# A change to a kernel

A Trainium2 kernel in Tile. Each change is traced through the code before it is run; then its result is given, and at the end why.

## The inputs

The reference program's inputs, by name, type and shape:

~~~text
x: float32 [8, 256, 256]
ctx_1024: float32 [8, 120, 256]
L0_attn_Wq: float32 [256, 1024]
L0_attn_Wk: float32 [256, 1024]
L0_attn_Wv: float32 [256, 1024]
L0_attn_Wo: float32 [1024, 256]
L0_attn_bo: float32 [256]
L0_xattn_Wq: float32 [256, 256]
L0_xattn_Wk: float32 [256, 256]
L0_xattn_Wv: float32 [256, 256]
L0_xattn_gru_wih: float32 [768, 256]
L0_xattn_gru_whh: float32 [768, 256]
L0_xattn_gru_bih: float32 [768]
L0_xattn_gru_bhh: float32 [768]
L0_xattn_slot_norm_w: float32 [256]
L0_xattn_input_norm_w: float32 [256]
L0_ffn_gate_w: float32 [256, 8]
L0_ffn_gate_b: float32 [8]
L0_ffn_sh_w1: float32 [256, 1024]
L0_ffn_sh_b1: float32 [1024]
L0_ffn_sh_w2: float32 [1024, 256]
L0_ffn_sh_b2: float32 [256]
L0_ffn_ew1: float32 [8, 256, 1024]
L0_ffn_eb1: float32 [8, 1024]
L0_ffn_ew2: float32 [8, 1024, 256]
L0_ffn_eb2: float32 [8, 256]
~~~

## The kernel

This version passes the check below.

~~~python
from contextlib import ExitStack
import concourse.bass as bass
import concourse.tile as tile
from concourse import mybir
from concourse.bass import ds, ts
from concourse.masks import make_identity
from concourse._compat import with_exitstack
F32 = mybir.dt.float32
AF = mybir.ActivationFunctionType
ALU = mybir.AluOpType
AX = mybir.AxisListType
B, S, D = 8, 256, 256
NT = B * S
MC = 120
H, HD = 16, 64
NE, FF = 8, 1024
P = 128
DC = D // P
BLK = 512
NBLK = NT // BLK
NSUB = BLK // P
BPB = BLK // S
NPAIR = H // 2
FC = FF // P
ITERS = 3
LN_EPS = 1e-5
RMS_EPS = 1e-6
ATT_EPS = 1e-6
TOPK_EPS = 1e-9
NEG = -1e9
@with_exitstack
def decoder_kernel(
    ctx: ExitStack,
    tc: tile.TileContext,
    x: bass.AP,
    cx: bass.AP,
    wq: bass.AP,
    wk: bass.AP,
    wv: bass.AP,
    wo: bass.AP,
    xwq: bass.AP,
    xwk: bass.AP,
    xwv: bass.AP,
    wihT: bass.AP,
    whhT: bass.AP,
    gate_w: bass.AP,
    sh_w1: bass.AP,
    sh_w2: bass.AP,
    ew1: bass.AP,
    ew2: bass.AP,
    vecs: bass.AP,
    rows: bass.AP,
    b2: bass.AP,
    out: bass.AP,
):
    nc = tc.nc
    const = ctx.enter_context(tc.tile_pool(name="const", bufs=1))
    act = ctx.enter_context(tc.tile_pool(name="act", bufs=1))
    stat = ctx.enter_context(tc.tile_pool(name="stat", bufs=4))
    wff = ctx.enter_context(tc.tile_pool(name="wff", bufs=2))
    ps_big = ctx.enter_context(tc.tile_pool(name="ps_big", bufs=2, space=bass.MemoryType.PSUM))
    ps_bk = ctx.enter_context(tc.tile_pool(name="ps_bk", bufs=4, space=bass.MemoryType.PSUM))
    def big(name):
        return ps_big.tile([P, 2, 512], F32, tag="big", name=name)
    def bank(name):
        return ps_bk.tile([P, 512], F32, tag="bk", name=name)
    flip = [0]
    def evac(dst, src):
        flip[0] ^= 1
        if flip[0]:
            nc.vector.tensor_copy(dst, src)
        else:
            nc.scalar.copy(dst, src)
    X = [act.tile([P, NSUB, D], F32, tag=f"X{i}", name=f"X{i}") for i in range(NBLK)]
    XT = [act.tile([P, DC, BLK], F32, tag=f"XT{i}", name=f"XT{i}") for i in range(NBLK)]
    def load_x(i):
        nc.sync.dma_start(X[i], x[ts(i, BLK), :].rearrange("(n p) d -> p n d", p=P))
    ident = const.tile([P, P], F32, name="ident")
    make_identity(nc, ident)
    ones = const.tile([P, P], F32, name="ones")
    nc.vector.memset(ones, 1.0)
    eps_ln = const.tile([P, 1], F32, name="eps_ln")
    nc.vector.memset(eps_ln, LN_EPS)
    eps_rms = const.tile([P, 1], F32, name="eps_rms")
    nc.vector.memset(eps_rms, RMS_EPS)
    mask = const.tile([P, 384], F32, name="mask")
    nc.vector.memset(mask, 0.0)
    for c0 in (0, 256):
        nc.gpsimd.affine_select(
            out=mask[:, c0 : c0 + P],
            in_=mask[:, c0 : c0 + P],
            compare_op=ALU.is_ge,
            fill=NEG,
            base=0,
            pattern=[[-1, P]],
            channel_multiplier=1,
        )
    rank = const.tile([P, NE], F32, name="rank")
    nc.gpsimd.iota(
        rank, pattern=[[-1, NE]], base=NE, channel_multiplier=0, allow_small_or_imprecise_dtypes=True
    )
    load_x(0)
    vec_sb = const.tile([P, vecs.shape[1]], F32, name="vec_sb")
    row_sb = const.tile([1, rows.shape[1]], F32, name="row_sb")
    b2_sb = const.tile([NE + 1, D], F32, name="b2_sb")
    gate_sb = const.tile([P, DC, NE], F32, name="gate_sb")
    b1c = vec_sb[:, 0 : (NE + 1) * FC].rearrange("p (e c) -> p e c", c=FC)
    v0 = (NE + 1) * FC
    bih = vec_sb[:, v0 : v0 + 6]
    bhh = vec_sb[:, v0 + 6 : v0 + 12]
    w_slot = vec_sb[:, v0 + 12 : v0 + 14]
    w_inp = vec_sb[:, v0 + 14 : v0 + 16]
    bo_row = row_sb[:, 0:D]
    gb_row = row_sb[:, D : D + NE]
    xwq_sb = const.tile([P, DC, D], F32, name="xwq_sb")
    xwk_sb = const.tile([P, DC, D], F32, name="xwk_sb")
    xwv_sb = const.tile([P, DC, D], F32, name="xwv_sb")
    wih_sb = const.tile([P, DC, 3 * D], F32, name="wih_sb")
    whh_sb = const.tile([P, DC, 3 * D], F32, name="whh_sb")
    def load_stage2():
        for t, w in ((xwk_sb, xwk), (xwq_sb, xwq), (xwv_sb, xwv), (wih_sb, wihT), (whh_sb, whhT), (gate_sb, gate_w)):
            nc.sync.dma_start(t, w.rearrange("(c p) o -> p c o", p=P))
        nc.sync.dma_start(b2_sb, b2)
    def load_expert(e):
        w1, w2 = (sh_w1, sh_w2) if e == NE else (ew1[e], ew2[e])
        w1_sb = wff.tile([P, DC, FF], F32, tag="w1", name=f"w1_{e}")
        w2_sb = wff.tile([P, FC, D], F32, tag="w2", name=f"w2_{e}")
        nc.sync.dma_start(w1_sb, w1.rearrange("(c p) f -> p c f", p=P))
        nc.sync.dma_start(w2_sb, w2.rearrange("(c p) d -> p c d", p=P))
        return w1_sb, w2_sb
    def to_feature_major(i):
        for dc in range(DC):
            pt = bank(f"xt_{i}_{dc}")
            for n in range(NSUB):
                nc.tensor.transpose(pt[:, ts(n, P)], X[i][:, n, ts(dc, P)], ident)
            evac(XT[i][:, dc, :], pt)
    def layernorm(i):
        mv = stat.tile([P, NSUB, 2], F32, tag="mv", name="mv")
        for n in range(NSUB):
            st = stat.tile([P, 6], F32, tag="bnst", name="bnst")
            nc.vector.bn_stats(st, X[i][:, n, :])
            nc.vector.bn_aggr(mv[:, n, :], st)
        rstd = stat.tile([P, NSUB], F32, tag="rstd", name="rstd")
        nc.scalar.activation(rstd, mv[:, :, 1], AF.Sqrt, bias=eps_ln)
        nc.vector.reciprocal(rstd, rstd)
        for n in range(NSUB):
            nc.vector.tensor_scalar(
                X[i][:, n, :], X[i][:, n, :], mv[:, n, 0:1], rstd[:, n : n + 1], ALU.subtract, ALU.mult
            )
    with (
        tc.tile_pool(name="a1", bufs=1) as a1,
        tc.tile_pool(name="a2", bufs=2) as a2,
        tc.tile_pool(name="a4", bufs=4) as a4,
    ):
        wq_sb = a1.tile([P, DC, H * HD], F32, name="wq_sb")
        wk_sb = a1.tile([P, DC, H * HD], F32, name="wk_sb")
        wv_sb = a1.tile([P, DC, H * HD], F32, name="wv_sb")
        wo_sb = a1.tile([P, NPAIR, D], F32, name="wo_sb")
        for t, w in ((wv_sb, wv), (wq_sb, wq), (wk_sb, wk), (wo_sb, wo)):
            nc.sync.dma_start(t, w.rearrange("(c p) o -> p c o", p=P))
        nc.sync.dma_start(row_sb, rows)
        for i in range(1, NBLK):
            load_x(i)
        nc.sync.dma_start(vec_sb, vecs)
        load_stage2()
        for i in range(NBLK):
            to_feature_major(i)
            V = []
            for bi in range(BPB):
                v = a2.tile([P, 2, H * HD], F32, tag="v", name=f"v_{i}_{bi}", bufs=3)
                for j in range(2):
                    pv = big(f"pv_{i}_{bi}_{j}")
                    for hf in range(2):
                        for dc in range(DC):
                            nc.tensor.matmul(
                                pv[:, hf, :],
                                XT[i][:, dc, ts(2 * bi + j, P)],
                                wv_sb[:, dc, ts(hf, 512)],
                                start=dc == 0,
                                stop=dc == DC - 1,
                            )
                    evac(v[:, j, :], pv.rearrange("p a b -> p (a b)"))
                V.append(v)
            OT = [a2.tile([P, NPAIR, S], F32, tag="ot", name=f"ot_{i}_{bi}") for bi in range(BPB)]
            for qd in range(H // 4):
                qT = a2.tile([P, 2, BLK], F32, tag="qT", name=f"qT_{i}_{qd}")
                kT = a2.tile([P, 2, BLK], F32, tag="kT", name=f"kT_{i}_{qd}")
                for t, w in ((qT, wq_sb), (kT, wk_sb)):
                    pq = big(f"pq_{i}_{qd}")
                    for pr in range(2):
                        for dc in range(DC):
                            nc.tensor.matmul(
                                pq[:, pr, :],
                                w[:, dc, ts(2 * qd + pr, P)],
                                XT[i][:, dc, :],
                                start=dc == 0,
                                stop=dc == DC - 1,
                            )
                    if t is qT:
                        nc.scalar.mul(t, pq, HD**-0.5)
                    else:
                        nc.vector.tensor_copy(t, pq)
                for bi in range(BPB):
                    t0 = bi * S
                    sc = a2.tile([P, 4, 384], F32, tag="sc", name=f"sc_{i}_{qd}_{bi}", bufs=3)
                    for pr in range(2):
                        pp = big(f"pp_{i}_{qd}_{bi}_{pr}")
                        for hh in range(2):
                            r = slice(hh * HD, (hh + 1) * HD)
                            nc.tensor.matmul(
                                pp[:, hh, 0:P],
                                qT[r, pr, ds(t0, P)],
                                kT[r, pr, ds(t0, P)],
                                start=True,
                                stop=True,
                            )
                            nc.tensor.matmul(
                                pp[:, hh, P:384],
                                qT[r, pr, ds(t0 + P, P)],
                                kT[r, pr, ds(t0, S)],
                                start=True,
                                stop=True,
                            )
                        nc.vector.tensor_tensor(
                            sc[:, ts(pr, 2), :],
                            pp[:, :, 0:384],
                            mask.unsqueeze(1).to_broadcast([P, 2, 384]),
                            ALU.add,
                        )
                    seg = (slice(0, P), slice(P, 384))
                    nmax = stat.tile([P, 2, 4], F32, tag="nmax", name="nmax")
                    sums = stat.tile([P, 2, 4], F32, tag="sums", name="sums")
                    for t in range(2):
                        nc.vector.tensor_reduce(nmax[:, t, :], sc[:, :, seg[t]], AX.X, ALU.max, negate=True)
                    for h in range(4):
                        for t in range(2):
                            nc.scalar.activation(
                                sc[:, h, seg[t]],
                                sc[:, h, seg[t]],
                                AF.Exp,
                                bias=nmax[:, t, h : h + 1],
                                accum_out=sums[:, t, h : h + 1],
                            )
                    nc.vector.reciprocal(sums, sums)
                    for t in range(2):
                        w = seg[t].stop - seg[t].start
                        nc.gpsimd.tensor_tensor(
                            sc[:, :, seg[t]],
                            sc[:, :, seg[t]],
                            sums[:, t, :].unsqueeze(2).to_broadcast([P, 4, w]),
                            ALU.mult,
                        )
                    po = bank(f"po_{i}_{qd}_{bi}").rearrange("p (a b) -> p a b", b=S)
                    for h in range(4):
                        pt = bank(f"pt_{i}_{qd}_{bi}_{h}")
                        for c in range(3):
                            nc.tensor.transpose(pt[:, ts(c, P)], sc[:, h, ts(c, P)], ident)
                        pT = a4.tile([P, 384], F32, tag="pT", name="pT")
                        evac(pT, pt[:, 0:384])
                        r = slice((h % 2) * HD, (h % 2 + 1) * HD)
                        hc = ts(4 * qd + h, HD)
                        nc.tensor.matmul(
                            po[r, h // 2, 0:S], V[bi][:, 0, hc], pT[:, 0:S], start=True, stop=False
                        )
                        nc.tensor.matmul(
                            po[r, h // 2, P:S], V[bi][:, 1, hc], pT[:, S:384], start=False, stop=True
                        )
                    evac(OT[bi][:, ts(qd, 2), :], po)
            for n2 in range(NSUB // 2):
                py = bank(f"py_{i}_{n2}").rearrange("p (a b) -> p a b", b=D)
                for a in range(2):
                    for pr in range(NPAIR):
                        nc.tensor.matmul(
                            py[:, a, :], OT[n2][:, pr, ts(a, P)], wo_sb[:, pr, :], start=pr == 0, stop=False
                        )
                    nc.tensor.matmul(py[:, a, :], ones[0:1, :], bo_row, start=False, stop=True)
                nc.vector.tensor_tensor(X[i][:, ts(n2, 2), :], py, X[i][:, ts(n2, 2), :], ALU.add)
            layernorm(i)
            to_feature_major(i)
    experts = {NE: load_expert(NE), 0: load_expert(0)}
    with tc.tile_pool(name="b1", bufs=1) as b1, tc.tile_pool(name="b2", bufs=2) as b2p:
        M = b1.tile([P, DC, B, MC], F32, name="M")
        G = b1.tile([MC, B, 3 * D], F32, name="G")
        brz = b1.tile([P, 4], F32, name="brz")
        nc.vector.tensor_tensor(brz, bih[:, 0:4], bhh[:, 0:4], ALU.add)
        with tc.tile_pool(name="bp", bufs=1) as bp:
            c_sb = bp.tile([MC, B, D], F32, name="c_sb")
            nc.sync.dma_start(c_sb, cx.rearrange("b m d -> m b d"))
            csq = bp.tile([MC, B, D], F32, name="csq")
            nc.gpsimd.tensor_tensor(csq, c_sb, c_sb, ALU.mult)
            cr = bp.tile([MC, B], F32, name="cr")
            nc.vector.tensor_reduce(cr, csq, AX.X, ALU.add)
            nc.scalar.activation(cr, cr, AF.Sqrt, bias=eps_rms[:MC], scale=1.0 / D)
            nc.vector.reciprocal(cr, cr)
            nc.gpsimd.tensor_tensor(c_sb, c_sb, cr.unsqueeze(2).to_broadcast([MC, B, D]), ALU.mult)
            pnT = bp.tile([P, DC, B, MC], F32, name="pnT")
            for dc in range(DC):
                for hf in range(2):
                    pt = bank(f"pn_{dc}_{hf}")
                    for k in range(4):
                        nc.tensor.transpose(
                            pt[:, ds(k * MC, MC)], c_sb[:, 4 * hf + k, ts(dc, P)], ident[:MC, :MC]
                        )
                    nc.vector.tensor_scalar(
                        pnT[:, dc, ts(hf, 4), :].rearrange("p b m -> p (b m)"),
                        pt[:, 0 : 4 * MC],
                        w_inp[:, dc : dc + 1],
                        None,
                        ALU.mult,
                    )
            AT = bp.tile([P, DC, D], F32, name="AT")
            C = bp.tile([P, DC, 3 * D], F32, name="C")
            for d in range(DC):
                pa = bank(f"pa_{d}")
                for o in range(DC):
                    nc.tensor.matmul(
                        pa[:, 0:D], xwk_sb[:, o, ts(d, P)], xwq_sb[:, o, :], start=o == 0, stop=o == DC - 1
                    )
                evac(AT[:, d, :], pa[:, 0:D])
                pc = big(f"pc_{d}")
                for hf in range(2):
                    for o in range(DC):
                        nc.tensor.matmul(
                            pc[:, hf, 0:384],
                            xwv_sb[:, o, ts(d, P)],
                            wih_sb[:, o, ts(hf, 384)],
                            start=o == 0,
                            stop=o == DC - 1,
                        )
                evac(C[:, d, :].rearrange("p (a b) -> p a b", a=2), pc[:, :, 0:384])
            for d in range(DC):
                for hf in range(2):
                    pm = bank(f"pm_{d}_{hf}")
                    for o in range(DC):
                        nc.tensor.matmul(
                            pm[:, 0 : 4 * MC],
                            AT[:, o, ts(d, P)],
                            pnT[:, o, ts(hf, 4), :].rearrange("p b m -> p (b m)"),
                            start=o == 0,
                            stop=o == DC - 1,
                        )
                    nc.vector.tensor_scalar(
                        M[:, d, ts(hf, 4), :].rearrange("p b m -> p (b m)"),
                        pm[:, 0 : 4 * MC],
                        w_slot[:, d : d + 1],
                        D**-0.5,
                        ALU.mult,
                        ALU.mult,
                    )
            for b in range(B):
                pg = big(f"pg_{b}")
                for hf in range(2):
                    for o in range(DC):
                        nc.tensor.matmul(
                            pg[:MC, hf, 0:384],
                            pnT[:, o, b, :],
                            C[:, o, ts(hf, 384)],
                            start=o == 0,
                            stop=o == DC - 1,
                        )
                evac(G[:, b, :].rearrange("p (a c) -> p a c", a=2), pg[:MC, :, 0:384])
        def attend(it, i):
            sq = b2p.tile([P, DC, BLK], F32, tag="sq", name=f"sq_{it}_{i}")
            nc.gpsimd.tensor_tensor(sq, XT[i], XT[i], ALU.mult)
            pr = bank(f"pr_{it}_{i}")
            for dc in range(DC):
                nc.tensor.matmul(pr[:MC, :], ones[:, :MC], sq[:, dc, :], start=dc == 0, stop=dc == DC - 1)
            rr = b2p.tile([MC, BLK], F32, tag="rr", name=f"rr_{it}_{i}")
            nc.scalar.activation(rr, pr[:MC, :], AF.Sqrt, bias=eps_rms[:MC], scale=1.0 / D)
            nc.vector.reciprocal(rr, rr)
            pz = bank(f"pz_{it}_{i}")
            for bi in range(BPB):
                for dc in range(DC):
                    nc.tensor.matmul(
                        pz[:MC, ts(bi, S)],
                        M[:, dc, BPB * i + bi, :],
                        XT[i][:, dc, ts(bi, S)],
                        start=dc == 0,
                        stop=dc == DC - 1,
                    )
            at = b2p.tile([MC, BPB, S], F32, tag="at", name=f"at_{it}_{i}", bufs=4)
            atf = at.rearrange("p a b -> p (a b)")
            nc.vector.tensor_tensor(atf, pz[:MC, :], rr, ALU.mult)
            nm = stat.tile([MC, BPB], F32, tag="nm", name="nm")
            sm = stat.tile([MC, BPB], F32, tag="sm", name="sm")
            nc.vector.tensor_reduce(nm, at, AX.X, ALU.max, negate=True)
            for bi in range(BPB):
                nc.scalar.activation(
                    at[:, bi, :], at[:, bi, :], AF.Exp, bias=nm[:, bi : bi + 1], accum_out=sm[:, bi : bi + 1]
                )
            nc.vector.reciprocal(sm, sm)
            nc.gpsimd.tensor_tensor(at, at, sm.unsqueeze(2).to_broadcast([MC, BPB, S]), ALU.mult)
            pd = bank(f"pd_{it}_{i}")
            nc.tensor.matmul(pd[:MC, :], ones[:MC, :MC], atf, start=True, stop=True)
            den = b2p.tile([MC, BLK], F32, tag="rr", name=f"den_{it}_{i}")
            nc.vector.tensor_scalar(den, pd[:MC, :], ATT_EPS, None, ALU.add)
            nc.vector.reciprocal(den, den)
            nc.vector.tensor_tensor(atf, atf, den, ALU.mult)
            return at
        def gru(it, i, at):
            sT = XT[i]
            def gate(g, hidden, given):
                pg = big(f"gate_{it}_{i}_{g}")
                for oc in range(DC):
                    o = ts(DC * g + oc, P)
                    if hidden:
                        for dc in range(DC):
                            nc.tensor.matmul(
                                pg[:, oc, :],
                                whh_sb[:, dc, o],
                                sT[:, dc, :],
                                start=dc == 0,
                                stop=not given and dc == DC - 1,
                            )
                    if given:
                        for bi in range(BPB):
                            nc.tensor.matmul(
                                pg[:, oc, ts(bi, S)],
                                G[:, BPB * i + bi, o],
                                at[:, bi, :],
                                start=not hidden,
                                stop=not hidden or bi == BPB - 1,
                            )
                return pg
            def tmp(tag):
                return b2p.tile([P, DC, BLK], F32, tag=tag, name=f"{tag}_{it}_{i}")
            r, z, n = tmp("r"), tmp("z"), tmp("n")
            p_r = gate(0, True, True)
            for oc in range(DC):
                nc.scalar.activation(r[:, oc, :], p_r[:, oc, :], AF.Sigmoid, bias=brz[:, oc : oc + 1])
            p_h = gate(2, True, False)
            for oc in range(DC):
                nc.vector.scalar_tensor_tensor(
                    n[:, oc, :], p_h[:, oc, :], bhh[:, 4 + oc : 5 + oc], r[:, oc, :], ALU.add, ALU.mult
                )
            p_x = gate(2, False, True)
            nc.vector.tensor_tensor(n, p_x, n, ALU.add)
            p_z = gate(1, True, True)
            for oc in range(DC):
                nc.scalar.activation(z[:, oc, :], p_z[:, oc, :], AF.Sigmoid, bias=brz[:, 2 + oc : 3 + oc])
            for oc in range(DC):
                nc.scalar.activation(n[:, oc, :], n[:, oc, :], AF.Tanh, bias=bih[:, 4 + oc : 5 + oc])
            nc.gpsimd.tensor_tensor(r, sT, n, ALU.subtract)
            nc.gpsimd.tensor_tensor(r, r, z, ALU.mult)
            nc.vector.tensor_tensor(sT, r, n, ALU.add)
        for it in range(ITERS):
            ats = [attend(it, i) for i in range(NBLK)]
            for i in range(NBLK):
                gru(it, i, ats[i])
        for i in range(NBLK):
            for n2 in range(NSUB // 2):
                pt = bank(f"st_{i}_{n2}").rearrange("p (a b) -> p a b", b=D)
                for a in range(2):
                    for dc in range(DC):
                        nc.tensor.transpose(
                            pt[:, a, ts(dc, P)], XT[i][:, dc, ts(2 * n2 + a, P)], ident
                        )
                nc.vector.tensor_tensor(X[i][:, ts(n2, 2), :], pt, X[i][:, ts(n2, 2), :], ALU.add)
            layernorm(i)
            to_feature_major(i)
    with tc.tile_pool(name="f1", bufs=1) as f1, tc.tile_pool(name="f2", bufs=2) as f2:
        W = []
        WT = []
        def route(i):
            shape = [P, NSUB, NE]
            def t(name):
                return f2.tile(shape, F32, tag=name, name=f"{name}_{i}")
            def s(name):
                return f2.tile([P, NSUB], F32, tag=name, name=f"{name}_{i}")
            def wide(a):
                return a.unsqueeze(2).to_broadcast(shape)
            def tt(o, a, b, op):
                nc.vector.tensor_tensor(o, a, b, op)
            pl = bank(f"pl_{i}")[:, 0 : NSUB * NE].rearrange("p (n e) -> p n e", e=NE)
            for n in range(NSUB):
                for dc in range(DC):
                    nc.tensor.matmul(
                        pl[:, n, :], XT[i][:, dc, ts(n, P)], gate_sb[:, dc, :], start=dc == 0, stop=False
                    )
                nc.tensor.matmul(pl[:, n, :], ones[0:1, :], gb_row, start=False, stop=True)
            pb, mx, sm = t("pb"), s("mx"), s("sm")
            nc.vector.tensor_reduce(mx, pl, AX.X, ALU.max)
            tt(pb, pl, wide(mx), ALU.subtract)
            nc.scalar.activation(pb, pb, AF.Exp)
            nc.vector.tensor_reduce(sm, pb, AX.X, ALU.add)
            nc.vector.reciprocal(sm, sm)
            tt(pb, pb, wide(sm), ALU.mult)
            rankb = rank.unsqueeze(1).to_broadcast(shape)
            def best(src, k):
                top, first, hot = s(f"top{k}"), s(f"first{k}"), t(f"hot{k}")
                nc.vector.tensor_reduce(top, src, AX.X, ALU.max)
                tt(hot, src, wide(top), ALU.is_equal)
                tt(hot, hot, rankb, ALU.mult)
                nc.vector.tensor_reduce(first, hot, AX.X, ALU.max)
                tt(hot, hot, wide(first), ALU.is_equal)
                return top, hot
            top1, hot1 = best(pb, 1)
            rest = t("rest")
            nc.vector.scalar_tensor_tensor(rest, hot1, -2.0, pb, ALU.mult, ALU.add)
            top2, hot2 = best(rest, 2)
            den = s("den")
            tt(den, top1, top2, ALU.add)
            nc.vector.tensor_scalar(den, den, TOPK_EPS, None, ALU.add)
            nc.vector.reciprocal(den, den)
            tt(hot1, hot1, hot2, ALU.add)
            tt(hot1, hot1, pb, ALU.mult)
            w = f1.tile([P, NSUB, NE + 1], F32, tag=f"w{i}", name=f"w{i}")
            nc.vector.memset(w, 1.0)
            tt(w[:, :, 0:NE], hot1, wide(den), ALU.mult)
            pw = bank(f"pw_{i}")
            for n in range(NSUB):
                nc.tensor.matmul(pw[: NE + 1, ts(n, P)], w[:, n, :], ident, start=True, stop=True)
            wT = f1.tile([NE + 1, BLK], F32, tag=f"wT{i}", name=f"wT{i}")
            nc.vector.tensor_copy(wT, pw[: NE + 1, :])
            W.append(w)
            WT.append(wT)
        def up(e, i):
            w1_sb = experts[e][0]
            hT = f2.tile([P, FC, BLK], F32, tag="hT", name=f"hT_{e}_{i}")
            for c2 in range(FC // 2):
                ph = big(f"ph_{e}_{i}_{c2}")
                for a in range(2):
                    c = 2 * c2 + a
                    for dc in range(DC):
                        nc.tensor.matmul(
                            ph[:, a, :],
                            w1_sb[:, dc, ts(c, P)],
                            XT[i][:, dc, :],
                            start=dc == 0,
                            stop=dc == DC - 1,
                        )
                    nc.scalar.activation(
                        hT[:, c, :], ph[:, a, :], AF.Gelu_apprx_tanh, bias=b1c[:, e, c : c + 1]
                    )
            return hT
        def down(e, i, hT):
            w2_sb = experts[e][1]
            for n2 in range(NSUB // 2):
                po = bank(f"pf_{e}_{i}_{n2}").rearrange("p (a b) -> p a b", b=D)
                for a in range(2):
                    n = 2 * n2 + a
                    for c in range(FC):
                        nc.tensor.matmul(
                            po[:, a, :],
                            hT[:, c, ts(n, P)],
                            w2_sb[:, c, :],
                            start=c == 0,
                            stop=e != NE and c == FC - 1,
                        )
                    if e == NE:
                        nc.tensor.matmul(po[:, a, :], WT[i][:, ts(n, P)], b2_sb, start=False, stop=True)
                if e == NE:
                    xs = X[i][:, ts(n2, 2), :].rearrange("p a b -> p (a b)")
                    nc.vector.scalar_tensor_tensor(
                        xs, xs, 2.0, po.rearrange("p a b -> p (a b)"), ALU.mult, ALU.add
                    )
                else:
                    for a in range(2):
                        n = 2 * n2 + a
                        nc.vector.scalar_tensor_tensor(
                            X[i][:, n, :], po[:, a, :], W[i][:, n, e : e + 1], X[i][:, n, :], ALU.mult, ALU.add
                        )
            if e == NE - 1:
                layernorm(i)
                nc.sync.dma_start(out[ts(i, BLK), :].rearrange("(n p) d -> p n d", p=P), X[i])
        for i in range(NBLK):
            route(i)
        pending = None
        for e in (NE, *range(NE)):
            if e not in experts:
                experts[e] = load_expert(e)
            for i in range(NBLK):
                hT = up(e, i)
                if pending is not None:
                    down(*pending)
                pending = (e, i, hT)
        down(*pending)
def kernel(**inputs):
    import numpy as _np
    import concourse.bacc as _bacc
    import concourse.tile as _tile
    from concourse import mybir as _mybir
    from concourse.bass_utils import run_bass_kernel_spmd as _run
    a = {k: _np.asarray(v) for k, v in inputs.items()}
    def columns(v):
        return v.reshape(-1, P).T
    b1 = _np.concatenate([a["L0_ffn_eb1"].reshape(-1), a["L0_ffn_sh_b1"]])
    vecs = _np.concatenate(
        [
            columns(v)
            for v in (
                b1,
                a["L0_xattn_gru_bih"],
                a["L0_xattn_gru_bhh"],
                a["L0_xattn_slot_norm_w"],
                a["L0_xattn_input_norm_w"],
            )
        ],
        axis=1,
    )
    rows = _np.concatenate([a["L0_attn_bo"], a["L0_ffn_gate_b"]])[None, :]
    b2 = _np.concatenate([a["L0_ffn_eb2"], a["L0_ffn_sh_b2"][None, :]], axis=0)
    args_np = [
        ("x", a["x"].reshape(NT, D)),
        ("ctx", a["ctx_1024"]),
        ("wq", a["L0_attn_Wq"]),
        ("wk", a["L0_attn_Wk"]),
        ("wv", a["L0_attn_Wv"]),
        ("wo", a["L0_attn_Wo"]),
        ("xwq", a["L0_xattn_Wq"]),
        ("xwk", a["L0_xattn_Wk"]),
        ("xwv", a["L0_xattn_Wv"]),
        ("wihT", a["L0_xattn_gru_wih"].T),
        ("whhT", a["L0_xattn_gru_whh"].T),
        ("gate_w", a["L0_ffn_gate_w"]),
        ("sh_w1", a["L0_ffn_sh_w1"]),
        ("sh_w2", a["L0_ffn_sh_w2"]),
        ("ew1", a["L0_ffn_ew1"]),
        ("ew2", a["L0_ffn_ew2"]),
        ("vecs", vecs),
        ("rows", rows),
        ("b2", b2),
    ]
    nc = _bacc.Bacc("TRN2", target_bir_lowering=False, num_devices=1)
    arrays, args = {}, []
    for name, v in args_np:
        v = _np.ascontiguousarray(v)
        arrays[f"in_{name}_dram"] = v
        args.append(
            nc.dram_tensor(f"in_{name}_dram", v.shape, _mybir.dt.from_np(v.dtype), kind="ExternalInput").ap()
        )
    args.append(nc.dram_tensor("out_0_dram", (NT, D), F32, kind="ExternalOutput").ap())
    with _tile.TileContext(nc) as tc:
        decoder_kernel(tc, *args)
    r = _run(nc, [arrays], core_ids=[0])
    return r.results[0]["out_0_dram"].reshape(B, S, D)
~~~

## The check

Each version is built for the chip and then run in the instruction-level simulator with its race detector on. The run must end, and the outputs must be finite and agree with the reference within bounds. A version can fail by a data race, a semaphore race, a deadlock, NaN or inf, wrong values, a read of memory that it has not written, or a refusal by the build. The simulator fills memory that was never written with NaN and refuses most reads of bytes that still belong to an earlier tile. Tile gives a tile its slot at its first write; tiles of one tag take their slots in the order in which the code first writes them, while other ready work may be reordered; a deadlock over slots is found when the kernel is built.

## Change 1, to the kernel above

~~~diff
--- before.py
+++ after.py
@@ -6,6 +6,7 @@
 from concourse.masks import make_identity
 from concourse._compat import with_exitstack
 F32 = mybir.dt.float32
+I32 = mybir.dt.int32
 AF = mybir.ActivationFunctionType
 ALU = mybir.AluOpType
 AX = mybir.AxisListType
@@ -23,6 +24,9 @@
 NPAIR = H // 2
 FC = FF // P
 ITERS = 3
+RT = 256
+NTILE = (2 * NT + NE * (RT - 1)) // RT
+NSTEP = NT // RT
 LN_EPS = 1e-5
 RMS_EPS = 1e-6
 ATT_EPS = 1e-6
@@ -57,7 +61,6 @@
     const = ctx.enter_context(tc.tile_pool(name="const", bufs=1))
     act = ctx.enter_context(tc.tile_pool(name="act", bufs=1))
     stat = ctx.enter_context(tc.tile_pool(name="stat", bufs=4))
-    wff = ctx.enter_context(tc.tile_pool(name="wff", bufs=2))
     ps_big = ctx.enter_context(tc.tile_pool(name="ps_big", bufs=2, space=bass.MemoryType.PSUM))
     ps_bk = ctx.enter_context(tc.tile_pool(name="ps_bk", bufs=4, space=bass.MemoryType.PSUM))
     def big(name):
@@ -99,6 +102,10 @@
     nc.gpsimd.iota(
         rank, pattern=[[-1, NE]], base=NE, channel_multiplier=0, allow_small_or_imprecise_dtypes=True
     )
+    xd = tc.dram_tile([NTILE * RT, D], F32, name="xd")
+    yd = tc.dram_tile([NTILE * RT, D], F32, name="yd")
+    zeros = const.tile([P, D], F32, name="zeros")
+    nc.gpsimd.memset(zeros, 0.0)
     load_x(0)
     vec_sb = const.tile([P, vecs.shape[1]], F32, name="vec_sb")
     row_sb = const.tile([1, rows.shape[1]], F32, name="row_sb")
@@ -121,12 +128,11 @@
         for t, w in ((xwk_sb, xwk), (xwq_sb, xwq), (xwv_sb, xwv), (wih_sb, wihT), (whh_sb, whhT), (gate_sb, gate_w)):
             nc.sync.dma_start(t, w.rearrange("(c p) o -> p c o", p=P))
         nc.sync.dma_start(b2_sb, b2)
-    def load_expert(e):
-        w1, w2 = (sh_w1, sh_w2) if e == NE else (ew1[e], ew2[e])
-        w1_sb = wff.tile([P, DC, FF], F32, tag="w1", name=f"w1_{e}")
-        w2_sb = wff.tile([P, FC, D], F32, tag="w2", name=f"w2_{e}")
-        nc.sync.dma_start(w1_sb, w1.rearrange("(c p) f -> p c f", p=P))
-        nc.sync.dma_start(w2_sb, w2.rearrange("(c p) d -> p c d", p=P))
+    def load_shared():
+        w1_sb = const.tile([P, DC, FF], F32, name="sh1")
+        w2_sb = const.tile([P, FC, D], F32, name="sh2")
+        nc.sync.dma_start(w1_sb, sh_w1.rearrange("(c p) f -> p c f", p=P))
+        nc.sync.dma_start(w2_sb, sh_w2.rearrange("(c p) d -> p c d", p=P))
         return w1_sb, w2_sb
     def to_feature_major(i):
         for dc in range(DC):
@@ -134,18 +140,18 @@
             for n in range(NSUB):
                 nc.tensor.transpose(pt[:, ts(n, P)], X[i][:, n, ts(dc, P)], ident)
             evac(XT[i][:, dc, :], pt)
-    def layernorm(i):
+    def layernorm(x):
         mv = stat.tile([P, NSUB, 2], F32, tag="mv", name="mv")
         for n in range(NSUB):
             st = stat.tile([P, 6], F32, tag="bnst", name="bnst")
-            nc.vector.bn_stats(st, X[i][:, n, :])
+            nc.vector.bn_stats(st, x[:, n, :])
             nc.vector.bn_aggr(mv[:, n, :], st)
         rstd = stat.tile([P, NSUB], F32, tag="rstd", name="rstd")
         nc.scalar.activation(rstd, mv[:, :, 1], AF.Sqrt, bias=eps_ln)
         nc.vector.reciprocal(rstd, rstd)
         for n in range(NSUB):
             nc.vector.tensor_scalar(
-                X[i][:, n, :], X[i][:, n, :], mv[:, n, 0:1], rstd[:, n : n + 1], ALU.subtract, ALU.mult
+                x[:, n, :], x[:, n, :], mv[:, n, 0:1], rstd[:, n : n + 1], ALU.subtract, ALU.mult
             )
     with (
         tc.tile_pool(name="a1", bufs=1) as a1,
@@ -163,6 +169,9 @@
             load_x(i)
         nc.sync.dma_start(vec_sb, vecs)
         load_stage2()
+        nc.sync.dma_start(
+            xd.rearrange("(p r) d -> p r d", p=P), zeros.unsqueeze(1).to_broadcast([P, NTILE * RT // P, D])
+        )
         for i in range(NBLK):
             to_feature_major(i)
             V = []
@@ -275,9 +284,9 @@
                         )
                     nc.tensor.matmul(py[:, a, :], ones[0:1, :], bo_row, start=False, stop=True)
                 nc.vector.tensor_tensor(X[i][:, ts(n2, 2), :], py, X[i][:, ts(n2, 2), :], ALU.add)
-            layernorm(i)
+            layernorm(X[i])
             to_feature_major(i)
-    experts = {NE: load_expert(NE), 0: load_expert(0)}
+    shared = load_shared()
     with tc.tile_pool(name="b1", bufs=1) as b1, tc.tile_pool(name="b2", bufs=2) as b2p:
         M = b1.tile([P, DC, B, MC], F32, name="M")
         G = b1.tile([MC, B, 3 * D], F32, name="G")
@@ -456,11 +465,40 @@
                             pt[:, a, ts(dc, P)], XT[i][:, dc, ts(2 * n2 + a, P)], ident
                         )
                 nc.vector.tensor_tensor(X[i][:, ts(n2, 2), :], pt, X[i][:, ts(n2, 2), :], ALU.add)
-            layernorm(i)
+            layernorm(X[i])
             to_feature_major(i)
-    with tc.tile_pool(name="f1", bufs=1) as f1, tc.tile_pool(name="f2", bufs=2) as f2:
-        W = []
+    with (
+        tc.tile_pool(name="f1", bufs=1) as f1,
+        tc.tile_pool(name="f2", bufs=2) as f2,
+        tc.tile_pool(name="wff", bufs=2) as wff,
+    ):
+        nsub_all = NBLK * NSUB
+        hot1 = f1.tile([P, nsub_all, NE], F32, name="hot1")
+        hot2 = f1.tile([P, nsub_all, NE], F32, name="hot2")
+        wt1 = f1.tile([P, nsub_all], F32, name="wt1")
+        wt2 = f1.tile([P, nsub_all], F32, name="wt2")
         WT = []
+        upper = f1.tile([P, P], F32, name="upper")
+        nc.vector.memset(upper, 1.0)
+        nc.gpsimd.affine_select(
+            out=upper,
+            in_=upper,
+            compare_op=ALU.is_gt,
+            fill=0.0,
+            base=0,
+            pattern=[[1, P]],
+            channel_multiplier=-1,
+        )
+        steps = f1.tile([P, NSTEP], F32, name="steps")
+        nc.gpsimd.iota(
+            steps, pattern=[[RT, NSTEP]], base=0, channel_multiplier=0, allow_small_or_imprecise_dtypes=True
+        )
+        tiles = f1.tile([P, NTILE], F32, name="tiles")
+        nc.gpsimd.iota(
+            tiles, pattern=[[1, NTILE]], base=0, channel_multiplier=0, allow_small_or_imprecise_dtypes=True
+        )
+        def tt(o, a, b, op):
+            nc.vector.tensor_tensor(o, a, b, op)
         def route(i):
             shape = [P, NSUB, NE]
             def t(name):
@@ -469,8 +507,6 @@
                 return f2.tile([P, NSUB], F32, tag=name, name=f"{name}_{i}")
             def wide(a):
                 return a.unsqueeze(2).to_broadcast(shape)
-            def tt(o, a, b, op):
-                nc.vector.tensor_tensor(o, a, b, op)
             pl = bank(f"pl_{i}")[:, 0 : NSUB * NE].rearrange("p (n e) -> p n e", e=NE)
             for n in range(NSUB):
                 for dc in range(DC):
@@ -486,95 +522,212 @@
             nc.vector.reciprocal(sm, sm)
             tt(pb, pb, wide(sm), ALU.mult)
             rankb = rank.unsqueeze(1).to_broadcast(shape)
-            def best(src, k):
-                top, first, hot = s(f"top{k}"), s(f"first{k}"), t(f"hot{k}")
+            def best(src, k, hot):
+                top, first = s(f"top{k}"), s(f"first{k}")
                 nc.vector.tensor_reduce(top, src, AX.X, ALU.max)
                 tt(hot, src, wide(top), ALU.is_equal)
                 tt(hot, hot, rankb, ALU.mult)
                 nc.vector.tensor_reduce(first, hot, AX.X, ALU.max)
                 tt(hot, hot, wide(first), ALU.is_equal)
-                return top, hot
-            top1, hot1 = best(pb, 1)
+                return top
+            blk = ts(i, NSUB)
+            top1 = best(pb, 1, hot1[:, blk, :])
             rest = t("rest")
-            nc.vector.scalar_tensor_tensor(rest, hot1, -2.0, pb, ALU.mult, ALU.add)
-            top2, hot2 = best(rest, 2)
+            nc.vector.scalar_tensor_tensor(rest, hot1[:, blk, :], -2.0, pb, ALU.mult, ALU.add)
+            top2 = best(rest, 2, hot2[:, blk, :])
             den = s("den")
             tt(den, top1, top2, ALU.add)
             nc.vector.tensor_scalar(den, den, TOPK_EPS, None, ALU.add)
             nc.vector.reciprocal(den, den)
-            tt(hot1, hot1, hot2, ALU.add)
-            tt(hot1, hot1, pb, ALU.mult)
-            w = f1.tile([P, NSUB, NE + 1], F32, tag=f"w{i}", name=f"w{i}")
+            tt(wt1[:, blk], top1, den, ALU.mult)
+            tt(wt2[:, blk], top2, den, ALU.mult)
+            w = f2.tile([P, NSUB, NE + 1], F32, tag="w", name=f"w{i}")
+            both = t("both")
             nc.vector.memset(w, 1.0)
-            tt(w[:, :, 0:NE], hot1, wide(den), ALU.mult)
+            tt(both, hot1[:, blk, :], hot2[:, blk, :], ALU.add)
+            tt(both, both, pb, ALU.mult)
+            tt(w[:, :, 0:NE], both, wide(den), ALU.mult)
             pw = bank(f"pw_{i}")
             for n in range(NSUB):
                 nc.tensor.matmul(pw[: NE + 1, ts(n, P)], w[:, n, :], ident, start=True, stop=True)
             wT = f1.tile([NE + 1, BLK], F32, tag=f"wT{i}", name=f"wT{i}")
             nc.vector.tensor_copy(wT, pw[: NE + 1, :])
-            W.append(w)
             WT.append(wT)
-        def up(e, i):
-            w1_sb = experts[e][0]
-            hT = f2.tile([P, FC, BLK], F32, tag="hT", name=f"hT_{e}_{i}")
+        def place():
+            shape = [P, nsub_all, NE]
+            cur = f1.tile(shape, F32, name="cur")
+            tt(cur, hot1, hot2, ALU.add)
+            pc = bank("place").rearrange("p (a n e) -> p a n e", n=nsub_all, e=NE)
+            for a, tri in ((0, upper), (1, ones)):
+                nc.tensor.matmul(
+                    pc[:, a, :, :].rearrange("p n e -> p (n e)"),
+                    tri,
+                    cur.rearrange("p n e -> p (n e)"),
+                    start=True,
+                    stop=True,
+                )
+            run = [f1.tile(shape, F32, name=f"run{k}") for k in range(2)]
+            nc.vector.tensor_copy(run[0], pc[:, 1, :, :])
+            k, step = 0, 1
+            while step < nsub_all:
+                nc.vector.tensor_copy(run[1 - k][:, 0:step, :], run[k][:, 0:step, :])
+                tt(run[1 - k][:, step:, :], run[k][:, step:, :], run[k][:, : nsub_all - step, :], ALU.add)
+                k, step = 1 - k, 2 * step
+            total = run[k][:, nsub_all - 1, :]
+            more = f1.tile([P, NE, NSTEP], F32, name="more")
+            tt(
+                more,
+                total.unsqueeze(2).to_broadcast([P, NE, NSTEP]),
+                steps.unsqueeze(1).to_broadcast([P, NE, NSTEP]),
+                ALU.is_gt,
+            )
+            num = f1.tile([P, NE], F32, name="num")
+            nc.vector.tensor_reduce(num, more, AX.X, ALU.add)
+            end = [f1.tile([P, NE], F32, name=f"end{k}") for k in range(2)]
+            nc.vector.tensor_copy(end[0], num)
+            q, step = 0, 1
+            while step < NE:
+                nc.vector.tensor_copy(end[1 - q][:, 0:step], end[q][:, 0:step])
+                tt(end[1 - q][:, step:], end[q][:, step:], end[q][:, : NE - step], ALU.add)
+                q, step = 1 - q, 2 * step
+            base = f1.tile([P, NE], F32, name="base")
+            tt(base, end[q], num, ALU.subtract)
+            nc.vector.tensor_scalar(base, base, float(RT), None, ALU.mult)
+            past = f1.tile([P, NTILE, NE], F32, name="past")
+            tt(
+                past,
+                end[q].unsqueeze(1).to_broadcast([P, NTILE, NE]),
+                tiles.unsqueeze(2).to_broadcast([P, NTILE, NE]),
+                ALU.is_le,
+            )
+            te = f1.tile([P, NTILE], F32, name="te")
+            nc.vector.tensor_reduce(te, past, AX.X, ALU.add)
+            nc.vector.tensor_scalar(te, te, float(NE - 1), None, ALU.min)
+            tei = f1.tile([P, NTILE], I32, name="tei")
+            nc.vector.tensor_copy(tei, te)
+            tt(run[k], run[k], pc[:, 1, :, :], ALU.subtract)
+            tt(run[k], run[k], pc[:, 0, :, :], ALU.add)
+            tt(run[k], run[k], base.unsqueeze(1).to_broadcast(shape), ALU.add)
+            slots = []
+            for j, hot in enumerate((hot1, hot2)):
+                tt(hot, hot, run[k], ALU.mult)
+                row = f1.tile([P, nsub_all], F32, name=f"row{j}")
+                nc.vector.tensor_reduce(row, hot, AX.X, ALU.add)
+                slot = f1.tile([P, nsub_all], I32, name=f"slot{j}")
+                nc.vector.tensor_copy(slot, row)
+                slots.append(slot)
+            return slots, tei
+        def up(w1_sb, bias, rhs, name, width):
+            hT = f2.tile([P, FC, width], F32, tag=f"hT{width}", name=f"hT_{name}")
             for c2 in range(FC // 2):
-                ph = big(f"ph_{e}_{i}_{c2}")
+                ph = big(f"ph_{name}_{c2}")
                 for a in range(2):
                     c = 2 * c2 + a
                     for dc in range(DC):
                         nc.tensor.matmul(
-                            ph[:, a, :],
+                            ph[:, a, 0:width],
                             w1_sb[:, dc, ts(c, P)],
-                            XT[i][:, dc, :],
+                            rhs[:, dc, :],
                             start=dc == 0,
                             stop=dc == DC - 1,
                         )
                     nc.scalar.activation(
-                        hT[:, c, :], ph[:, a, :], AF.Gelu_apprx_tanh, bias=b1c[:, e, c : c + 1]
+                        hT[:, c, :], ph[:, a, 0:width], AF.Gelu_apprx_tanh, bias=bias[:, c : c + 1]
                     )
             return hT
-        def down(e, i, hT):
-            w2_sb = experts[e][1]
+        Z = [f1.tile([P, NSUB, D], F32, name=f"Z{i}") for i in range(NBLK)]
+        def shared_up(i):
+            return up(shared[0], b1c[:, NE, :], XT[i], f"s{i}", BLK)
+        def shared_down(i, hT):
+            w2_sb = shared[1]
             for n2 in range(NSUB // 2):
-                po = bank(f"pf_{e}_{i}_{n2}").rearrange("p (a b) -> p a b", b=D)
+                po = bank(f"pf_s{i}_{n2}").rearrange("p (a b) -> p a b", b=D)
                 for a in range(2):
                     n = 2 * n2 + a
                     for c in range(FC):
-                        nc.tensor.matmul(
-                            po[:, a, :],
-                            hT[:, c, ts(n, P)],
-                            w2_sb[:, c, :],
-                            start=c == 0,
-                            stop=e != NE and c == FC - 1,
-                        )
-                    if e == NE:
-                        nc.tensor.matmul(po[:, a, :], WT[i][:, ts(n, P)], b2_sb, start=False, stop=True)
-                if e == NE:
-                    xs = X[i][:, ts(n2, 2), :].rearrange("p a b -> p (a b)")
-                    nc.vector.scalar_tensor_tensor(
-                        xs, xs, 2.0, po.rearrange("p a b -> p (a b)"), ALU.mult, ALU.add
-                    )
-                else:
-                    for a in range(2):
-                        n = 2 * n2 + a
-                        nc.vector.scalar_tensor_tensor(
-                            X[i][:, n, :], po[:, a, :], W[i][:, n, e : e + 1], X[i][:, n, :], ALU.mult, ALU.add
-                        )
-            if e == NE - 1:
-                layernorm(i)
-                nc.sync.dma_start(out[ts(i, BLK), :].rearrange("(n p) d -> p n d", p=P), X[i])
+                        nc.tensor.matmul(po[:, a, :], hT[:, c, ts(n, P)], w2_sb[:, c, :], start=c == 0, stop=False)
+                    nc.tensor.matmul(po[:, a, :], WT[i][:, ts(n, P)], b2_sb, start=False, stop=True)
+                nc.vector.scalar_tensor_tensor(
+                    Z[i][:, ts(n2, 2), :].rearrange("p a b -> p (a b)"),
+                    X[i][:, ts(n2, 2), :].rearrange("p a b -> p (a b)"),
+                    2.0,
+                    po.rearrange("p a b -> p (a b)"),
+                    ALU.mult,
+                    ALU.add,
+                )
+        def tile_in(t):
+            xg = f2.tile([P, 2, D], F32, tag="xg", name=f"xg_{t}")
+            nc.sync.dma_start(xg, xd[ts(t, RT), :].rearrange("(n p) d -> p n d", p=P))
+            e = nc.sync.value_load(tei[0:1, t : t + 1], min_val=0, max_val=NE - 1)
+            w1_sb = wff.tile([P, DC, FF], F32, tag="w1", name=f"w1_{t}")
+            w2_sb = wff.tile([P, FC, D], F32, tag="w2", name=f"w2_{t}")
+            bt = f2.tile([P, FC], F32, tag="bt", name=f"bt_{t}")
+            nc.sync.dma_start(bt, vecs[:, ds(e * FC, FC)])
+            nc.sync.dma_start(w1_sb, ew1[ds(e, 1), :, :].rearrange("e (c p) f -> p (e c) f", p=P))
+            nc.sync.dma_start(w2_sb, ew2[ds(e, 1), :, :].rearrange("e (c p) d -> p (e c) d", p=P))
+            pt = bank(f"xg_{t}").rearrange("p (c r) -> p c r", c=DC)
+            for dc in range(DC):
+                for n in range(2):
+                    nc.tensor.transpose(pt[:, dc, ts(n, P)], xg[:, n, ts(dc, P)], ident)
+            xgT = f2.tile([P, DC, RT], F32, tag="xgT", name=f"xgT_{t}")
+            nc.vector.tensor_copy(xgT, pt)
+            return w1_sb, w2_sb, bt, xgT
+        def tile_down(t, w2_sb, hT):
+            po = bank(f"pf_{t}").rearrange("p (a b) -> p a b", b=D)
+            for a in range(2):
+                for c in range(FC):
+                    nc.tensor.matmul(
+                        po[:, a, :], hT[:, c, ts(a, P)], w2_sb[:, c, :], start=c == 0, stop=c == FC - 1
+                    )
+            yo = f2.tile([P, 2, D], F32, tag="yo", name=f"yo_{t}")
+            nc.vector.tensor_copy(yo, po)
+            nc.sync.dma_start(yd[ts(t, RT), :].rearrange("(n p) d -> p n d", p=P), yo)
         for i in range(NBLK):
             route(i)
+        slots, tei = place()
+        for i in range(NBLK):
+            for n in range(NSUB):
+                for slot in slots:
+                    g = i * NSUB + n
+                    nc.gpsimd.indirect_dma_start(
+                        out=xd[:, :],
+                        out_offset=bass.IndirectOffsetOnAxis(ap=slot[:, g : g + 1], axis=0),
+                        in_=X[i][:, n, :],
+                        in_offset=None,
+                    )
         pending = None
-        for e in (NE, *range(NE)):
-            if e not in experts:
-                experts[e] = load_expert(e)
-            for i in range(NBLK):
-                hT = up(e, i)
-                if pending is not None:
-                    down(*pending)
-                pending = (e, i, hT)
-        down(*pending)
+        for i in range(NBLK // 2):
+            hT = shared_up(i)
+            if pending is not None:
+                shared_down(*pending)
+            pending = (i, hT)
+        shared_down(*pending)
+        pending = None
+        for t in range(NTILE):
+            w1_sb, w2_sb, bt, xgT = tile_in(t)
+            hT = up(w1_sb, bt, xgT, f"t{t}", RT)
+            if pending is not None:
+                tile_down(*pending)
+            pending = (t, w2_sb, hT)
+        tile_down(*pending)
+        for i in range(NBLK // 2, NBLK):
+            shared_down(i, shared_up(i))
+        for i in range(NBLK):
+            for n in range(NSUB):
+                g = i * NSUB + n
+                for slot, wt in zip(slots, (wt1, wt2)):
+                    y = f2.tile([P, D], F32, tag="y", name=f"y_{g}", bufs=6)
+                    nc.gpsimd.indirect_dma_start(
+                        out=y,
+                        out_offset=None,
+                        in_=yd[:, :],
+                        in_offset=bass.IndirectOffsetOnAxis(ap=slot[:, g : g + 1], axis=0),
+                    )
+                    nc.vector.scalar_tensor_tensor(
+                        Z[i][:, n, :], y, wt[:, g : g + 1], Z[i][:, n, :], ALU.mult, ALU.add
+                    )
+            layernorm(Z[i])
+            nc.sync.dma_start(out[ts(i, BLK), :].rearrange("(n p) d -> p n d", p=P), Z[i])
 def kernel(**inputs):
     import numpy as _np
     import concourse.bacc as _bacc
~~~

### Trace

1. Hunks in order.
   - Constants: I32, RT=256, NTILE=(4096+2040)//256=23, NSTEP=2048//256=8.
   - The early `wff` pool is removed and reopened in the last stage.
   - New DRAM tiles `xd`, `yd` [5888,256], and SBUF `zeros`.
   - `load_shared` puts `sh1`, `sh2` in `const`; `layernorm` takes a tile.
   - A sync DMA zero-fills `xd`.
   - Last stage: `hot1`/`hot2`/`wt1`/`wt2` over 16 sub-blocks; `upper`, `steps`, `tiles`.
   - `route` writes slices; `place` computes row slots and tile experts.
   - `up`, `shared_down`, `tile_in`, `tile_down` are new or reworked; X rows are scattered to `xd`, results gathered from `yd`, and `Z` is normalised and stored.

2. Does SBUF still hold everything in the last stage? Bytes per partition, rounded to 32.
   - const: ident and ones 1024, eps 64, mask 1536, rank 32, zeros 1024, vec 352, row 1056, b2 1024, gate 64, xw* 6144, wih/whh 12288, sh1/sh2 16384: 40992.
   - act 32768; stat 896. Running total 74656.
   - f1: hot 1024, wt 128, upper 512, steps 32, tiles 96, wT 8192, cur 512, run 1024, more 256, num/end/base 128, past 736, te/tei 192, row/slot 256, Z 16384: 29472.
   - f2: routing 1536, hT512 32768, hT256 16384, xg/xgT/yo 12288, bt 64, y 6144: 69184.
   - wff 32768. Total 206080.
   The Trainium skill's SBUF page gives 224 KiB less 16 KiB of descriptor scratch, about 208 KiB. That leaves about 6,750 bytes. The attention stage drops from 204704 to 189344.

3. Could untagged list tiles (`run{k}`, `end{k}`, `Z{i}`) share one slot of a one-buffer pool? Each carries a distinct `name=`, and no assignment target names a single tile there. The printed lines do not show the builder's tag rule when only a name is given; with the name as tag each has its own slot. A small risk remains, with no contradiction shown.

4. Is the prefix right? `upper` keeps 1 where j-p>0, so the matmul yields, at partition j, the count over p<j. `ones` yields the sub-block total on all partitions. `pc` is [P,4,16,8]; a=0 takes columns 0..127, a=1 columns 128..255 of one bank. The second start clears written-bits but, per the skill's PSUM page, not data, and the first group is already finished. Counts of 0/1 values are exact.

5. Scan by hand: step=1, k 0→1; step=2, k→0; step=4, k→1; step=8, k→0. Each trip fills 0:step by copy and step:16 by add from the other tile, so there is no in-place overlap and no unwritten piece. `total` is row 15. Expert scan: steps 1,2,4, q ends at 1, all 8 columns written. `more` counts s*256 < total: a total of 0 gives 0, 256 gives 1, 257 gives 2, 2048 gives 8. A token picks an expert at most once, so eight steps suffice.

6. Can a slot exceed `xd`? The sum of ceil(c/256) is at most floor((4096+8*255)/256)=23, so the last row is at most 5887. Base is (end-num)*256; `run[k]` minus the sub-block total, plus the partition prefix, plus base is unique per (token, expert). A token's two experts differ because `rest` lowers the first by 2. So scatter indices do not repeat.

7. Is the tile's expert right? `past` counts end[e] <= t: with num=(2,0,3,...), end=(2,2,5,...), t=0 gives 0, t=2 gives 2. Trailing tiles give 8, clipped to 7. Their rows, and padding rows, hold the zero fill: 128 partitions times 46 rows equals 5888. No NaN enters.

8. Are the weights preserved? Formerly (hot1+hot2)*pb*den; now `top1*den` and `top2*den`, with top2 equal to pb at hot2 since -2*0+pb is exact. `both` is formed before `place` overwrites `hot1`, `hot2` with slot products; `cur` is also computed first. `wT` still carries the eight gates plus 1.0, so expert b2 and shared b2 enter in `shared_down`. The tile path leaves b2 out, so nothing is doubled. `Z` starts as 2X plus the shared output, as `xs` did.

9. Dynamic loads: `value_load(tei[0:1, t:t+1], 0, 7)` is on sync, as are the three DMAs using e. `vecs[:, ds(e*FC, FC)]` ends at column 64 at most of 88, and columns 8e..8e+7 are that expert's b1. In `ew1[ds(e,1)]` the grouped (e c) has e stride 262144 = 2*131072; in ew2 262144 = 8*32768, so both merge. Results match [P,2,1024] and [P,8,256].

10. DRAM ordering: could `xg` load before the scatters land? Every scatter names `out=xd[:, :]`, which overlaps `xd[ts(t, RT), :]` and the zero fill, so Tile's RAW/WAW tracking supplies the waits; scatters also follow one another. Gathers name `yd[:, :]`, overlapping all 23 stores. The last store is t=22 via the final `tile_down`. Every row is written first, with padded tiles included.

11. Slot cycles. Trip t=0: tile_in, up. t=1: tile_in, up, tile_down(0). t=2: w1_2 needs up(0) done, w2_2 and hT_2 need tile_down(0), both earlier in code. t=22 needs tile_down(20), emitted in trip 21. In code order the t=2 loads stand after the yd store of tile 0, whose producers need nothing later. `big` has two slots with the Gelu releasing each; `bk` has four, one or two live. `y` has six, each consumed at once. No cycle.

12. Operands: `pt` and `po` in `tile_*` use 512 fp32, one bank; `ph[:, a, 0:width]` stays in a bank. Each VectorE op has at most one PSUM input: `run[k]` with `pc`, X with `po`, `xgT` copy from `pt`. GpSimd touches only SBUF and DRAM. The indirect DMAs sit on gpsimd, as the skill's DMA page requires. The int32 copies take exact small integers. Output rows are 1024 bytes.

13. Shared path: i=0,1 use the pending pair, i=2,3 run after the tiles; hT512 has two slots and each down follows its up. All four Z tiles are filled in both halves before the gathers add. X is never rewritten after the scatters begin.

14. Forecast: the riskiest new access is the tile loop's read of `xd` after data-dependent scatters; the whole-tensor `out=xd[:, :]` together with the full zero fill closes it. The remaining doubt is builder acceptance of untagged names, register use and about 6.7 KB of headroom. No fault was found, so a pass is expected.

Verdict before the run: it passes the check (chance of passing: 77 in 100).

### Result

The version passed the check. It also gave the right result on a Trainium2 chip.

## Why change 1 passed

A near version produced NaN or inf:

~~~text
NonfiniteError: xd_3976 has 58368 nan elements, 89.0625%
~~~

From that version to this one:

~~~diff
--- before.py
+++ after.py
@@ -103,4 +103,8 @@
         rank, pattern=[[-1, NE]], base=NE, channel_multiplier=0, allow_small_or_imprecise_dtypes=True
     )
+    xd = tc.dram_tile([NTILE * RT, D], F32, name="xd")
+    yd = tc.dram_tile([NTILE * RT, D], F32, name="yd")
+    zeros = const.tile([P, D], F32, name="zeros")
+    nc.gpsimd.memset(zeros, 0.0)
     load_x(0)
     vec_sb = const.tile([P, vecs.shape[1]], F32, name="vec_sb")
@@ -166,4 +170,7 @@
         nc.sync.dma_start(vec_sb, vecs)
         load_stage2()
+        nc.sync.dma_start(
+            xd.rearrange("(p r) d -> p r d", p=P), zeros.unsqueeze(1).to_broadcast([P, NTILE * RT // P, D])
+        )
         for i in range(NBLK):
             to_feature_major(i)
@@ -466,6 +473,4 @@
         tc.tile_pool(name="wff", bufs=2) as wff,
     ):
-        xd = tc.dram_tile([NTILE * RT, D], F32, name="xd")
-        yd = tc.dram_tile([NTILE * RT, D], F32, name="yd")
         nsub_all = NBLK * NSUB
         hot1 = f1.tile([P, nsub_all, NE], F32, name="hot1")
~~~

The weakest place is the read `nc.sync.dma_start(xg, xd[ts(t, RT), :]...)`. It takes all 256 rows of a tile, while the scatters write only the rows named in `slot`. There are 23*256 = 5888 rows and 2*2048 = 4096 scattered ones, so 1792 rows are padding.

The DMA of `zeros.unsqueeze(1).to_broadcast([P, NTILE * RT // P, D])` into `xd` closes this: 128 partitions times 46 rows is 5888. It stands before the scatters in code order, and both name the whole `xd`, so Tile orders the fill first. `nc.gpsimd.memset(zeros, 0.0)` supplies its source.

The near version lacks these lines. Its message counts 58368 NaN elements at 89.0625%, so the array has 65536 = 256*256 elements, one tile read. That is 228 rows unwritten and 28 scattered, likely a partly filled tile of one expert; the message names neither tile nor expert. The deciding rule, that memory never written holds NaN, comes from the check's description; the message agrees. Moving the allocation matters because the early fill needs `xd`. The near version on a chip: not run.

The trace in hindsight. The forecast was right. Step 7 decided it: "Trailing tiles give 8, clipped to 7", with padding rows at zero from 128*46 = 5888 rows; step 10 adds the order of fill, scatter and read. Recounted and confirmed: 23 tiles, 206080 bytes with about 6,750 left, 204704 and 189344 for attention, the scans ending at `k` 0 and `q` 1, strides 262144. Step 3 rested on an unprinted builder rule for tiles with only a `name`, and step 10 on Tile tracking DRAM tiles under indirect offsets; the result settles both, with the builder's acceptance of `value_load` and the headroom.

To carry over. When a change scatters rows by computed index into a padded DRAM buffer and later reads whole tiles of it, check that a full write of the buffer, ordered before the scatters, covers every padding row and trailing tile.
